# A change to a kernel

A Trainium2 kernel in raw Bass for eight cores. Each change is traced through the code before it is run; then its result is given, and at the end why.

## The inputs

From the reference program:

~~~python
kernel_name = 'mk_sandwich_d1_jaxref_2048_e48b06'
def setup_inputs(seed: int = 0):
    np.random.seed(seed)
    _w = jnp.asarray
    def _L0_attn_setup():
        import jax, jax.numpy as jnp
        import numpy as np
        DIM = 2048
        N_HEADS = 32
        N_KV_HEADS = 8
        HEAD_DIM = DIM // N_HEADS
        ROPE_BASE = 10000.0
        BATCH = 2
        SEQ = 2048
        def _rope_cos_sin(seq_len, dtype=jnp.float32):
            inv_freq = 1.0 / ROPE_BASE ** (jnp.arange(0, HEAD_DIM, 2, dtype=jnp.float32) / HEAD_DIM)
            pos = jnp.arange(seq_len, dtype=jnp.float32)
            freqs = pos[:, None] * inv_freq[None, :]
            return (jnp.cos(freqs).astype(dtype), jnp.sin(freqs).astype(dtype))
        def _apply_rope(x, cos, sin):
            cos = cos[None, None, :, :]
            sin = sin[None, None, :, :]
            x_even = x[..., ::2]
            x_odd = x[..., 1::2]
            rot_even = x_even * cos - x_odd * sin
            rot_odd = x_even * sin + x_odd * cos
            out = jnp.stack((rot_even, rot_odd), axis=-1)
            return out.reshape(x.shape)
        key = jax.random.key(seed)
        ks = jax.random.split(key, 5)
        s = 0.02
        return {'x': jax.random.normal(ks[0], (BATCH, SEQ, DIM), dtype=jnp.float32), 'wq': jax.random.normal(ks[1], (DIM, N_HEADS * HEAD_DIM), dtype=jnp.float32) * s, 'wk': jax.random.normal(ks[2], (DIM, N_KV_HEADS * HEAD_DIM), dtype=jnp.float32) * s, 'wv': jax.random.normal(ks[3], (DIM, N_KV_HEADS * HEAD_DIM), dtype=jnp.float32) * s, 'wo': jax.random.normal(ks[4], (DIM, DIM), dtype=jnp.float32) * s}
    _L0_attn_in = _L0_attn_setup()
    def _L0_ffn_setup():
        import jax, jax.numpy as jnp
        import numpy as np
        ZERO_POINT = 128.0
        def _dequant(wq, scale):
            return (wq.astype(jnp.float32) - ZERO_POINT) * scale[:, None]
        key = jax.random.key(seed)
        ks = jax.random.split(key, 7)
        H, I = (2048, 8192)
        B, S = (2, 2048)
        hidden_state = jax.random.normal(ks[0], (B, S, H), dtype=jnp.float32)
        gate_w = jax.random.randint(ks[1], (I, H), 0, 256, dtype=jnp.int32)
        up_w = jax.random.randint(ks[2], (I, H), 0, 256, dtype=jnp.int32)
        down_w = jax.random.randint(ks[3], (H, I), 0, 256, dtype=jnp.int32)
        gate_scale = jax.random.uniform(ks[4], (I,), dtype=jnp.float32) * 0.02
        up_scale = jax.random.uniform(ks[5], (I,), dtype=jnp.float32) * 0.02
        down_scale = jax.random.uniform(ks[6], (H,), dtype=jnp.float32) * 0.02
        return {'hidden_state': hidden_state, 'gate_w': gate_w, 'gate_scale': gate_scale, 'up_w': up_w, 'up_scale': up_scale, 'down_w': down_w, 'down_scale': down_scale}
    _L0_ffn_in = _L0_ffn_setup()
    _d = {
        "L0_attn_x": _L0_attn_in["x"],
        "L0_attn_wq": _L0_attn_in["wq"],
        "L0_attn_wk": _L0_attn_in["wk"],
        "L0_attn_wv": _L0_attn_in["wv"],
        "L0_attn_wo": _L0_attn_in["wo"],
        "L0_ffn_gate_w": _L0_ffn_in["gate_w"],
        "L0_ffn_gate_scale": _L0_ffn_in["gate_scale"],
        "L0_ffn_up_w": _L0_ffn_in["up_w"],
        "L0_ffn_up_scale": _L0_ffn_in["up_scale"],
        "L0_ffn_down_w": _L0_ffn_in["down_w"],
        "L0_ffn_down_scale": _L0_ffn_in["down_scale"],
    }
    _x0 = _d["L0_attn_x"]
    _d["L0_attn_x"] = jax.random.normal(jax.random.fold_in(jax.random.key(seed), 1), (4, 2048, 2048), dtype=_x0.dtype)
    del _x0
    return _d
~~~

## The kernel

This version passes the check below.

~~~python
import ml_dtypes
import numpy as np
from collections import namedtuple
from contextlib import ExitStack
import concourse.bass as bass
import concourse.mybir as mybir
from concourse.bass_utils import run_bass_kernel_spmd
F32 = mybir.dt.float32
BF16 = mybir.dt.bfloat16
I32 = mybir.dt.int32
AX = mybir.AxisListType.X
OP = mybir.AluOpType
ACT = mybir.ActivationFunctionType
DIM = 2048
SEQ = 2048
HD = 64
EPS = 1e-5
KB = 1024
NX = 16
NP = 8
NG = 8
XS = 3
FS = 5
LAG = 3
PS = 5
QOFF = 13
NST = 32 * 9
QSTART = [0, 4, 9, 13, 18, 22, 27, 31]
TRSLOT = [29, 34, 43, 47]
TRBANK = [7, 6, 6, 7]
BOUND = 8
NIB = 64
WS = 4
DS = 8
def _bank_pieces():
    def piece(cc, ch, off):
        s = max((cc // 2) * 128 + 64 * (cc % 2), ch * 512)
        return (cc, s, (ch + 1) * 512 - s, off)
    lo = [[piece(0, 0, 0)],
          [piece(1, 0, 0), piece(7, 0, 448)],
          [piece(2, 0, 0), piece(6, 0, 384)],
          [piece(3, 0, 0), piece(5, 0, 320)],
          [piece(4, 0, 256)]]
    hi = [[piece(8, 1, 0)],
          [piece(9, 1, 0), piece(15, 1, 448)],
          [piece(10, 1, 0), piece(14, 1, 384)],
          [piece(11, 1, 0), piece(13, 1, 320)],
          [piece(12, 1, 256)]]
    full = [[piece(cc, 1, 0)] for cc in range(8)]
    return [(lo[0], lo[1]), (lo[2], lo[3]), (lo[4], full[0]),
            (full[1], hi[0]), (full[2], hi[1]), (full[3], hi[2]),
            (full[4], hi[3]), (hi[4], full[5]), (full[6], full[7])]
STEPS = _bank_pieces()
STEP_COLS = [(0, 1024), (0, 1024), (256, 1024), (0, 1024), (0, 1024), (0, 1024),
             (0, 1024), (256, 1024), (0, 1024)]
STEP_MASKS = [[(0, 512, 2), (960, 64, 1)], [(0, 512, 2), (384, 448, 2)], [(256, 64, 1)],
              [(512, 64, 1)], [(512, 448, 2)], [(512, 384, 2)], [(512, 320, 2)],
              [(256, 64, 1)], []]
MASKED_STEPS = sum(1 for m in STEP_MASKS if m)
def masks_through(i):
    h, s = divmod(i, 9)
    return h * MASKED_STEPS + sum(1 for m in STEP_MASKS[:s + 1] if m)
class Ctx:
    pass
class Chain:
    def __init__(self, e, sem):
        self.e, self.sem, self.n = e, sem, 0
    def inc(self, ins):
        ins.then_inc(self.sem, 1)
        self.n += 1
    def wait(self):
        self.e.wait_ge(self.sem, self.n)
SEMS = """const_in wv_in wo_inA wo_inB dsc_in gs_in out_st
eye_rdy ln_mv ln_rstd ln_done xt_tr xt_ev k_mm v_mm k_rd k_rot v_ev kt_tr kt_ev
kn_rdy kn_t kn_diag kn_b q_mm q_rd q2_rdy c_rdy q_rot q_tr q_ev
s_mm exp_done mask_done pv_mm den_rdy att_done
o_mm o_ev o_mv o_rstd x2_add x2_mv x2_rstd l3_done l3_tr l3_evA l3_evB
wz g_mm u_mm silu_done h_done wz_d
d_mm y_mm y_ev y_mv xr_done out_add
self_dve self_act""".split()
GROUPS = [("x_in", XS), ("wk_in", 4), ("wq_in", 2), ("xo_in", 2), ("x2_st", 2),
          ("x2_in", NP), ("w_in", WS), ("wd_in", DS)]
Sems = namedtuple("Sems", SEMS + [n for n, _ in GROUPS])
def build_nc():
    nc = bass.Bass("TRN2", target_bir_lowering=False)
    c = Ctx()
    c.nc = nc
    din = lambda name, shape, dt: nc.dram_tensor(name, list(shape), dt, kind="ExternalInput").ap()
    c.xb = din("xb", [SEQ, DIM], F32)
    c.xown = din("xown", [1024, DIM], F32)
    c.wq_p = din("wq_p", [NG, 128, 4096], F32)
    c.wk_p = din("wk_p", [4, 128, 2048], F32)
    c.wv_p = din("wv_p", [4, 128, 2048], F32)
    c.wo_p = din("wo_p", [4, 128, 8192], F32)
    c.wg_p = din("wg_p", [64, 128, 2048], I32)
    c.wu_p = din("wu_p", [64, 128, 2048], I32)
    c.wd_p = din("wd_p", [4, 16, 128, 2048], I32)
    c.gsc = din("gsc", [128, 64], F32)
    c.usc = din("usc", [128, 64], F32)
    c.dsc = din("dsc", [1, 2048], F32)
    c.qcos = din("qcos", [128, 256], F32)
    c.qsin = din("qsin", [128, 256], F32)
    c.kcos = din("kcos", [128, 512], F32)
    c.ksin = din("ksin", [128, 512], F32)
    c.mask = din("mask", [128, 64], BF16)
    c.eye = din("eye", [128, 128], F32)
    c.out = nc.dram_tensor("out", [1024, DIM], F32, kind="ExternalOutput").ap()
    c.x2scr = nc.dram_tensor("x2scr", [1024, DIM], F32).ap()
    with ExitStack() as top:
        one = lambda n: top.enter_context(nc.semaphore(n))
        c.s = Sems(*[one(n) for n in SEMS],
                   *[[one(f"{n}{k}") for k in range(m)] for n, m in GROUPS])
        sb = lambda name, shape, dt: top.enter_context(nc.sbuf_tensor(name, shape, dt))
        END = 206976
        slab = sb("slab", [128, END // 2], BF16)
        def vb(off, cols, parts=128):
            return slab[0:parts, off // 2:off // 2 + cols]
        def vf(off, cols, parts=128):
            return slab[0:parts, off // 2:off // 2 + 2 * cols].bitcast(F32)
        c.kT = vb(0, 16384, 65)
        c.v = vb(32 * KB, 12288)
        c.wk = vb(56 * KB, 8192)
        c.wv = vb(72 * KB, 8192)
        c.xown_t = vb(88 * KB, 16384)
        c.xt = [vf((120 + 8 * i) * KB, 2048) for i in range(XS)]
        c.l1 = [vb((144 + 4 * i) * KB, 2048) for i in range(2)]
        c.attT = vb(120 * KB, 16384)
        c.wq = [vb((152 + 8 * i) * KB, 4096) for i in range(2)]
        c.fm = [vb((168 + 4 * i) * KB, 2048) for i in range(FS)]
        c.qT = [vb((168 + 8 * i) * KB, 4096, 65) for i in range(2)]
        c.p = [vb((184 + 2 * i) * KB, 1024) for i in range(PS)]
        c.kcos_s = vf(188 * KB, 512)
        c.ksin_s = vf(190 * KB, 512)
        c.kt4 = [vf((194 + i) * KB, 256) for i in range(4)]
        c.rden = vf(194 * KB, 1024)
        c.ones8 = vf(184 * KB, 128, 8)
        c.kdiag = vf(184 * KB + 512, 8, 8)
        c.kc = vf(184 * KB + 544, 1, 8)
        c.krot = [vb((198 + i) * KB, 512) for i in range(2)]
        c.ksq = vb(200 * KB, 512)
        c.qrot = vb(198 * KB, 264 * NP)
        c.wo = [vb((56 + 16 * i) * KB, 8192) for i in range(4)]
        c.ap = [vf((32 + 8 * i) * KB, 2048) for i in range(2)]
        c.xo = [vf(152 * KB, 2048), vf(48 * KB, 2048)]
        c.l3 = [vb((184 + 4 * i) * KB, 2048) for i in range(2)]
        c.ln3 = vb(0, 16384)
        c.hdn = vb(32 * KB, 65536)
        c.wg = [vb((160 + 8 * i) * KB, 2048) for i in range(WS)]
        c.wu = [vb((164 + 8 * i) * KB, 2048) for i in range(WS)]
        c.gs = [vb(192 * KB + KB * i, 512) for i in range(4)]
        c.wd = [vb((160 + 4 * i) * KB, 2048) for i in range(DS)]
        c.y = vb(0, 16384)
        c.dsc_b = vf(192 * KB, 2048)
        c.x2r = [vf((32 + 8 * i) * KB, 2048) for i in range(NP)]
        c.gsc_s = vf(200 * KB, 64)
        c.usc_s = vf(200 * KB + 256, 64)
        c.ystat = vf(200 * KB + 512, 8 * 24)
        c.pview = lambda i, first, dist, n: vb((184 + 2 * i) * KB + 2 * first, n * dist).rearrange(
            "p (a r) -> p a r", a=n)[:, :, 0:64]
        c.nmr = sb("nmr", [128, 2], F32)
        c.negm = sb("negm", [128, 2], F32)
        c.qt4 = sb("qt4", [128, 512], F32)
        c.qcos_s = sb("qcos_s", [128, 256], F32)
        c.qsin_s = sb("qsin_s", [128, 256], F32)
        c.eye_f = sb("eye_f", [128, 128], F32)
        c.qsq = c.eye_f[:].bitcast(BF16)
        c.eye_b = sb("eye_b", [128, 128], BF16)
        c.mask_s = sb("mask_s", [128, 64], BF16)
        c.stat6 = sb("stat6", [128, 24], F32)
        c.mv = sb("mv", [128, 4], F32)
        c.lnt = sb("lnt", [128, 2], F32)
        c.rstd = sb("rstd", [128, 2], F32)
        c.epsv = sb("epsv", [128, 1], F32)
        c.knm = sb("knm", [128, 8], F32)
        c.kn8 = sb("kn8", [128, 8], F32)
        c.kmaxb = sb("kmaxb", [128, 8], F32)
        c.q2 = sb("q2", [128, 16], F32)
        c.cg = sb("cg", [128, 16], F32)
        c.ps = [top.enter_context(nc.psum_tensor(n, [128, 1024], F32))
                for n in ("ps01", "ps23", "ps45", "ps67")]
        c.block = top.enter_context(nc.Block())
        @c.block.sync
        def _(e):
            sp_program(c, e)
        @c.block.gpsimd
        def _(e):
            pool_program(c, e)
        @c.block.tensor
        def _(e):
            pe_program(c, e)
        @c.block.scalar
        def _(e):
            act_program(c, e)
        @c.block.vector
        def _(e):
            dve_program(c, e)
    return nc
def bank(c, i, n=1, parts=128):
    return c.ps[i // 2][0:parts, (i % 2) * 512:(i % 2 + n) * 512]
def q_bank(g, p):
    return p % 4 if g == 0 else 6 + p % 2
def tr_bank(g, pp):
    return 4 + pp % 2 if g == 0 else TRBANK[pp]
def q_slot(g, p):
    return 36 * (g - 1) - QOFF + QSTART[p]
def tr_slot(g, pp):
    return 36 * (g - 1) - QOFF + TRSLOT[pp]
def unit(ib, hf):
    return ib + 2 * hf if ib < 2 else 2 * ib + hf
UNITS = [(0, 0), (1, 0), (0, 1), (1, 1)] + [(ib, hf) for ib in range(2, NIB) for hf in range(2)]
DBANK = [0, 2, 4, 6, 1, 3, 5, 7]
DREADY = [125, 125, 126, 126, 127, 127, 128, 128]
def last_pv(h, ch):
    return h * 9 + (2 if ch == 0 else 8)
def sp_program(c, e):
    s = c.s
    e.dma_start(out=c.xt[0], in_=c.xb[0:128, :]).then_inc(s.x_in[0], 16)
    e.dma_start(out=c.eye_f[:], in_=c.eye).then_inc(s.const_in, 16)
    e.dma_start(out=c.xt[1], in_=c.xb[128:256, :]).then_inc(s.x_in[1], 16)
    e.dma_start(out=c.kcos_s, in_=c.kcos).then_inc(s.const_in, 16)
    e.dma_start(out=c.ksin_s, in_=c.ksin).then_inc(s.const_in, 16)
    e.dma_start(out=c.qcos_s[:], in_=c.qcos).then_inc(s.const_in, 16)
    e.dma_start(out=c.qsin_s[:], in_=c.qsin).then_inc(s.const_in, 16)
    e.dma_start(out=c.mask_s[:], in_=c.mask).then_inc(s.const_in, 16)
    for t in range(2, NX):
        if t >= XS:
            e.wait_ge(s.ln_done, t - XS + 1)
        e.dma_start(out=c.xt[t % XS], in_=c.xb[t * 128:(t + 1) * 128, :]).then_inc(s.x_in[t % XS], 16)
    e.wait_ge(s.q_mm, 7 * NP)
    e.dma_start(out=c.xo[0], in_=c.xown[0:128, :]).then_inc(s.xo_in[0], 16)
    e.wait_ge(s.pv_mm, NST)
    e.dma_start(out=c.xo[1], in_=c.xown[128:256, :]).then_inc(s.xo_in[1], 16)
    for p in range(NP):
        e.wait_ge(s.x2_add, p + 1)
        e.dma_start(out=c.x2scr[p * 128:(p + 1) * 128, :], in_=c.ap[p % 2]).then_inc(s.x2_st[p % 2], 16)
        if p + 2 < NP:
            e.dma_start(out=c.xo[p % 2], in_=c.xown[(p + 2) * 128:(p + 3) * 128, :]).then_inc(s.xo_in[p % 2], 16)
    e.wait_ge(s.h_done, 2 * NIB)
    e.dma_start(out=c.dsc_b, in_=c.dsc.partition_broadcast(128)).then_inc(s.dsc_in, 16)
    e.wait_ge(s.x2_st[0], 4 * 16)
    e.wait_ge(s.x2_st[1], 4 * 16)
    e.wait_ge(s.d_mm, 3 * 15 + 8)
    for p in range(NP):
        e.dma_start(out=c.x2r[p], in_=c.x2scr[p * 128:(p + 1) * 128, :]).then_inc(s.x2_in[p], 16)
    for p in range(NP):
        for hf in range(2):
            e.wait_ge(s.out_add, 2 * p + hf + 1)
            e.dma_start(out=c.out[p * 128:(p + 1) * 128, hf * 1024:(hf + 1) * 1024],
                        in_=c.x2r[p][:, hf * 1024:(hf + 1) * 1024]).then_inc(s.out_st, 16)
    e.wait_ge(s.out_st, 2 * NP * 16)
def pool_program(c, e):
    s = c.s
    for k in range(4):
        e.dma_start(out=c.wk[:, k * 2048:(k + 1) * 2048], in_=c.wk_p[k]).then_inc(s.wk_in[k], 16)
    for k in range(4):
        e.dma_start(out=c.wv[:, k * 2048:(k + 1) * 2048], in_=c.wv_p[k]).then_inc(s.wv_in, 16)
    for g in range(NG):
        if g >= 2:
            e.wait_ge(s.q_mm, (g - 1) * NP)
        e.dma_start(out=c.wq[g % 2], in_=c.wq_p[g]).then_inc(s.wq_in[g % 2], 16)
        if g == 3:
            for k in range(2):
                e.dma_start(out=c.wo[k], in_=c.wo_p[k]).then_inc(s.wo_inA, 16)
    e.wait_ge(s.q_mm, NG * NP)
    for k in range(2, 4):
        e.dma_start(out=c.wo[k], in_=c.wo_p[k]).then_inc(s.wo_inB, 16)
    e.dma_start(out=c.wg[0], in_=c.wg_p[0]).then_inc(s.w_in[0], 16)
    e.dma_start(out=c.wu[0], in_=c.wu_p[0]).then_inc(s.w_in[0], 16)
    e.wait_ge(s.s_mm, NST)
    for ib in range(1, 3):
        e.dma_start(out=c.wg[ib], in_=c.wg_p[ib]).then_inc(s.w_in[ib], 16)
        e.dma_start(out=c.wu[ib], in_=c.wu_p[ib]).then_inc(s.w_in[ib], 16)
    e.wait_ge(s.q_tr, NG * 4)
    e.dma_start(out=c.gsc_s, in_=c.gsc).then_inc(s.gs_in, 16)
    e.dma_start(out=c.usc_s, in_=c.usc).then_inc(s.gs_in, 16)
    for ib in range(3, NIB):
        if ib == 3:
            e.wait_ge(s.l3_tr, NP)
        if ib >= WS:
            e.wait_ge(s.u_mm, unit(ib - WS, 1) + 1)
        e.dma_start(out=c.wg[ib % WS], in_=c.wg_p[ib]).then_inc(s.w_in[ib % WS], 16)
        e.dma_start(out=c.wu[ib % WS], in_=c.wu_p[ib]).then_inc(s.w_in[ib % WS], 16)
    for gi in range(64):
        if gi < DS:
            e.wait_ge(s.u_mm, unit(NIB - WS + gi // 2, 1) + 1)
        elif (gi - DS) % 16 == 15:
            e.wait_ge(s.y_mm, 8 * ((gi - DS) // 16 + 1))
        else:
            e.wait_ge(s.d_mm, gi - DS + 1 - (gi - DS) // 16)
        e.dma_start(out=c.wd[gi % DS], in_=c.wd_p[gi // 16, gi % 16]).then_inc(s.wd_in[gi % DS], 16)
def pe_program(c, e):
    s = c.s
    def xt_tr(t):
        e.wait_ge(s.ln_done, t + 1)
        if t >= 1:
            e.wait_ge(s.xt_ev, t)
        for dm in range(16):
            ins = e.transpose(bank(c, 0, 2).bitcast(BF16)[:, dm * 128:(dm + 1) * 128],
                              c.l1[t % 2][:, dm * 128:(dm + 1) * 128], c.eye_b[:])
        ins.then_inc(s.xt_tr, 1)
    def k_mm(t):
        e.wait_ge(s.xt_ev, t + 1)
        if t >= 2:
            e.wait_ge(s.k_rd, t - 1)
        for dm in range(16):
            if t == 0 and dm % 4 == 0:
                e.wait_ge(s.wk_in[dm // 4], 16)
            ins = e.matmul(bank(c, 2 + t % 2), c.fm[t % FS][:, dm * 128:(dm + 1) * 128],
                           c.wk[:, dm * 512:(dm + 1) * 512], start=(dm == 0), stop=(dm == 15))
        ins.then_inc(s.k_mm, 1)
    def v_mm(t):
        if t == 0:
            e.wait_ge(s.wv_in, 64)
        if t >= 2:
            e.wait_ge(s.v_ev, t - 1)
        for dm in range(16):
            ins = e.matmul(bank(c, 4 + t % 2), c.fm[t % FS][:, dm * 128:(dm + 1) * 128],
                           c.wv[:, dm * 512:(dm + 1) * 512], start=(dm == 0), stop=(dm == 15))
        ins.then_inc(s.v_mm, 1)
    def kt_tr(t):
        e.wait_ge(s.k_rot, t + 1)
        if t >= 1:
            e.wait_ge(s.kt_ev, t)
        for h in range(8):
            ins = e.transpose(bank(c, 6, parts=64).bitcast(BF16)[:, h * 128:(h + 1) * 128],
                              c.krot[t % 2][:, h * 64:(h + 1) * 64], c.eye_b[:])
        ins.then_inc(s.kt_tr, 1)
    e.wait_ge(s.eye_rdy, 1)
    xt_tr(0)
    for t in range(4):
        xt_tr(t + 1)
        k_mm(t)
    for t in range(4):
        kt_tr(t)
        v_mm(t)
    for t in range(4, NX):
        if t + 1 < NX:
            xt_tr(t + 1)
        k_mm(t)
        if t >= 5:
            kt_tr(t - 1)
        v_mm(t)
    kt_tr(NX - 1)
    def q_mms(g, p, lo, hi):
        if lo == 0:
            e.wait_ge(s.wq_in[g % 2], 16 * (g // 2 + 1))
            if g == 0:
                e.wait_ge(s.xt_ev, NX)
                e.wait_ge(s.k_rd, NX)
                if p >= 4:
                    e.wait_ge(s.q_rd, p - 3)
            else:
                e.wait_ge(s.q_rd, g * NP + p - 1)
                if g == 1 and p == 0:
                    e.wait_ge(s.kt_ev, NX)
                if p == 7:
                    e.wait_ge(s.q_ev, g * 4 + 1)
                elif g > 1 and p in (0, 2, 3):
                    e.wait_ge(s.q_ev, (g - 1) * 4 + (2, 0, 3, 4)[p])
        for dm in range(lo, hi):
            ins = e.matmul(bank(c, q_bank(g, p))[:, 0:256],
                           c.xown_t[:, dm * 1024 + p * 128:dm * 1024 + (p + 1) * 128],
                           c.wq[g % 2][:, dm * 256:(dm + 1) * 256], start=(dm == 0), stop=(dm == 15))
        if hi == 16:
            ins.then_inc(s.q_mm, 1)
    def q_trs(g, pp):
        e.wait_ge(s.q_rot, g * 2 + pp // 2 + 1)
        if g == 0:
            e.wait_ge(s.v_ev, NX)
            if pp >= 2:
                e.wait_ge(s.q_ev, pp - 1)
        else:
            e.wait_ge(s.q_rd, min(g * NP + (6, 7, 9, 10)[pp], NG * NP))
            e.wait_ge(s.q_ev, g * 4 + pp)
        b = bank(c, tr_bank(g, pp), parts=65).bitcast(BF16)
        for pl in range(2):
            for hh in range(4):
                q0 = (2 * pp + pl) * 264 + hh * 66
                ins = e.transpose(b[:, hh * 256 + pl * 128:hh * 256 + (pl + 1) * 128],
                                  c.qrot[:, q0:q0 + 65], c.eye_b[:])
        ins.then_inc(s.q_tr, 1)
    q_mms(0, 0, 0, 16)
    e.wait_ge(s.kn_rdy, 1)
    e.matmul(bank(c, 7, parts=8)[:, 0:128], c.knm[:], c.eye_f[:], start=True, stop=True).then_inc(s.kn_t, 1)
    q_mms(0, 1, 0, 16)
    e.wait_ge(s.kn_diag, 1)
    e.matmul(bank(c, 7)[:, 0:8], c.ones8[:], c.kdiag[:], start=True, stop=True).then_inc(s.kn_b, 1)
    for p in range(2, NP):
        q_mms(0, p, 0, 16)
    q_trs(0, 0)
    q_trs(0, 1)
    def scores(i):
        h, st = divmod(i, 9)
        g = h // 4
        if st == 0:
            e.wait_ge(s.q_ev, g * 4 + 2)
        if st == 2:
            e.wait_ge(s.q_ev, g * 4 + 4)
        if i < 2:
            e.wait_ge(s.kt_ev, NX)
            e.wait_ge(s.q_rd, NP)
        else:
            e.wait_ge(s.exp_done, i - 1)
        for b in range(2):
            for cc, q0, n, off in STEPS[st][b]:
                ins = e.matmul(bank(c, 2 * (i % 2) + b)[:, off:off + n],
                               c.kT[:, g * 2048 + cc * 128:g * 2048 + (cc + 1) * 128],
                               c.qT[g % 2][:, (h % 4) * 1024 + q0:(h % 4) * 1024 + q0 + n],
                               start=True, stop=True, skip_group_check=True)
        ins.then_inc(s.s_mm, 1)
    def values(i):
        h, st = divmod(i, 9)
        g = h // 4
        e.wait_ge(s.exp_done, i + 1)
        if STEP_MASKS[st]:
            e.wait_ge(s.mask_done, masks_through(i))
        if i == 0:
            e.wait_ge(s.v_ev, NX)
        for b in range(2):
            for cc, q0, n, off in STEPS[st][b]:
                ch = q0 // 512
                if cc == 0 and h >= 1:
                    e.wait_ge(s.att_done, 2 * (h - 1) + ch + 1)
                vcol = cc * 768 + (g // 2) * 192 + (g % 2) * 64
                ins = e.matmul(bank(c, 4 + ch)[:, q0 - ch * 512:q0 - ch * 512 + n],
                               c.v[:, vcol:vcol + 128],
                               c.p[i % PS][:, b * 512 + off:b * 512 + off + n],
                               start=(cc == 0), stop=(cc == (4 if ch == 0 else 7)),
                               skip_group_check=True)
        ins.then_inc(s.pv_mm, 1)
    for i in range(-QOFF, NST + LAG):
        if 0 <= i < NST:
            scores(i)
        if i == -QOFF + 6:
            q_trs(0, 2)
            q_trs(0, 3)
        if i >= LAG:
            values(i - LAG)
        for g in range(1, NG):
            for pp in range(4):
                if i == tr_slot(g, pp):
                    q_trs(g, pp)
            for p in range(NP):
                k = i - q_slot(g, p)
                if 0 <= k < 4:
                    q_mms(g, p, 4 * k, 4 * k + 4)
    def l3_tr(p):
        e.wait_ge(s.l3_done, p + 1)
        if p == 0:
            e.wait_ge(s.q_ev, NG * 4)
        else:
            e.wait_ge(s.l3_evA, p)
            e.wait_ge(s.l3_evB, p)
        for dm in range(16):
            ins = e.transpose(bank(c, 6, 2).bitcast(BF16)[:, dm * 128:(dm + 1) * 128],
                              c.l3[p % 2][:, dm * 128:(dm + 1) * 128], c.eye_b[:])
        ins.then_inc(s.l3_tr, 1)
    def o_mm(p, j, dm):
        return e.matmul(bank(c, (p * 4 + j) % 6), c.attT[:, dm * 1024 + p * 128:dm * 1024 + (p + 1) * 128],
                        c.wo[j][:, dm * 512:(dm + 1) * 512], start=(dm == 0), stop=(dm == 15),
                        skip_group_check=True)
    e.wait_ge(s.wo_inA, 32)
    e.wait_ge(s.wo_inB, 32)
    e.wait_ge(s.exp_done, NST)
    e.wait_ge(s.att_done, 60)
    for j in range(4):
        for dm in range(15):
            o_mm(0, j, dm)
    e.wait_ge(s.att_done, 64)
    for j in range(4):
        o_mm(0, j, 15).then_inc(s.o_mm, 1)
    for p in range(1, NP):
        for j in range(4):
            if p * 4 + j >= 6:
                e.wait_ge(s.o_ev, p * 4 + j - 5)
            for dm in range(16):
                ins = o_mm(p, j, dm)
            ins.then_inc(s.o_mm, 1)
        l3_tr(p - 1)
    def gate_mm(ib, hf):
        e.wait_ge(s.wz, 2 * ib + 1)
        if ib >= 2:
            e.wait_ge(s.silu_done, unit(ib - 2, hf) + 1)
        for dm in range(16):
            ins = e.matmul(bank(c, hf * 4 + ib % 2), c.wg[ib % WS][:, dm * 128:(dm + 1) * 128],
                           c.ln3[:, dm * 1024 + hf * 512:dm * 1024 + (hf + 1) * 512],
                           start=(dm == 0), stop=(dm == 15))
        ins.then_inc(s.g_mm, 1)
    def up_mm(ib, hf):
        e.wait_ge(s.wz, 2 * ib + 2)
        if ib >= 2:
            e.wait_ge(s.h_done, unit(ib - 2, hf) + 1)
        for dm in range(16):
            ins = e.matmul(bank(c, hf * 4 + 2 + ib % 2), c.wu[ib % WS][:, dm * 128:(dm + 1) * 128],
                           c.ln3[:, dm * 1024 + hf * 512:dm * 1024 + (hf + 1) * 512],
                           start=(dm == 0), stop=(dm == 15))
        ins.then_inc(s.u_mm, 1)
    e.wait_ge(s.l3_evA, 4)
    e.wait_ge(s.l3_evB, 4)
    e.wait_ge(s.o_ev, 31)
    gate_mm(0, 0)
    up_mm(0, 0)
    e.wait_ge(s.o_ev, 32)
    gate_mm(1, 0)
    l3_tr(NP - 1)
    up_mm(1, 0)
    e.wait_ge(s.l3_evA, NP)
    e.wait_ge(s.l3_evB, NP)
    for ib, hf in UNITS[2:]:
        gate_mm(ib, hf)
        up_mm(ib, hf)
    def d_mm(hq, tt, ic):
        return e.matmul(bank(c, DBANK[tt]), c.hdn[:, ic * 1024 + tt * 128:ic * 1024 + (tt + 1) * 128],
                        c.wd[(hq * 16 + ic // 4) % DS][:, (ic % 4) * 512:(ic % 4 + 1) * 512],
                        start=(ic == 0), stop=(ic == 63), skip_group_check=True)
    for hq in range(4):
        e.wait_ge(s.wz_d, hq * 16 + 1)
        for tt in range(8):
            if hq == 0:
                e.wait_ge(s.h_done, DREADY[tt])
            else:
                e.wait_ge(s.y_ev, (hq - 1) * 8 + tt + 1)
            for ic in range(4):
                ins = d_mm(hq, tt, ic)
        ins.then_inc(s.d_mm, 1)
        for icg in range(1, 15 if hq < 3 else 8):
            e.wait_ge(s.wz_d, hq * 16 + icg + 1)
            for ic in range(4 * icg, 4 * icg + 4):
                for tt in range(8):
                    ins = d_mm(hq, tt, ic)
            ins.then_inc(s.d_mm, 1)
        if hq < 3:
            e.wait_ge(s.wz_d, hq * 16 + 16)
            for tt in range(8):
                for ic in range(60, 64):
                    ins = d_mm(hq, tt, ic)
                ins.then_inc(s.y_mm, 1)
        else:
            e.wait_ge(s.wz_d, 64)
            for tt in range(8):
                for ic in range(32, 64):
                    ins = d_mm(hq, tt, ic)
                ins.then_inc(s.y_mm, 1)
def _preload_set(c, e, funcs):
    from concourse.hw_specs import get_activation_tables
    for idx, fns in enumerate(get_activation_tables(c.nc.m.arch).values()):
        if all(f in fns for f in funcs):
            return e.add_instruction(mybir.InstLoadActFuncSet(
                name=c.nc.get_next_instruction_name(),
                act_func_set_id=idx, ins=[], outs=[]))
    raise ValueError(f"no activation set contains {funcs}")
def act_program(c, e):
    s = c.s
    own = Chain(e, s.self_act)
    def inv_sqrt(k):
        own.inc(e.activation(out=c.lnt[:, k:k + 1], in_=c.mv[:, 2 * k + 1:2 * k + 2], func=ACT.Ln,
                             bias=c.epsv[:, 0:1], scale=1.0))
        own.wait()
        return e.activation(out=c.rstd[:, k:k + 1], in_=c.lnt[:, k:k + 1], func=ACT.Exp,
                            bias=0.0, scale=-0.5)
    _preload_set(c, e, [ACT.Exp, ACT.Ln])
    def rstd(t):
        e.wait_ge(s.ln_mv, t + 1)
        inv_sqrt(t % 2).then_inc(s.ln_rstd, 1)
    def xt_ev(t):
        e.wait_ge(s.xt_tr, t + 1)
        if t >= FS:
            e.wait_ge(s.v_mm, t - FS + 1)
        src = bank(c, 0, 2).bitcast(BF16)
        e.copy(out=c.fm[t % FS][:], in_=src)
        e.copy(out=c.xown_t.rearrange("p (d o) -> p d o", d=16)[:, :, t * 64:(t + 1) * 64],
               in_=src.rearrange("p (d o) -> p d o", d=16)[:, :, 0:64]).then_inc(s.xt_ev, 1)
    def v_ev(t):
        e.wait_ge(s.v_mm, t + 1)
        dst = c.v[:, t * 768:(t + 1) * 768].rearrange("p (j r) -> p j r", j=4)
        src = bank(c, 4 + t % 2).rearrange("p (j r) -> p j r", j=4)
        e.copy(out=dst[:, :, 0:64], in_=src[:, :, 0:64])
        e.copy(out=dst[:, :, 128:192], in_=src[:, :, 64:128]).then_inc(s.v_ev, 1)
    def kt_ev(t):
        e.wait_ge(s.kt_tr, t + 1)
        e.copy(out=c.kT.rearrange("p (h k) -> p h k", h=8)[0:64, :, t * 128:(t + 1) * 128],
               in_=bank(c, 6, parts=64).bitcast(BF16).rearrange("p (h k) -> p h k", h=8)).then_inc(s.kt_ev, 1)
    e.wait_ge(s.eye_rdy, 1)
    rstd(0)
    for t in range(5):
        rstd(t + 1)
        xt_ev(t)
    for t in range(4):
        kt_ev(t)
        v_ev(t)
    for t in range(4, NX):
        if t + 2 < NX:
            rstd(t + 2)
        if t + 1 < NX:
            xt_ev(t + 1)
        if t >= 5:
            kt_ev(t - 1)
        v_ev(t)
    kt_ev(NX - 1)
    def bound(g, hf):
        e.wait_ge(s.q2_rdy, g * 2 + hf + 1)
        own.inc(e.activation(out=c.cg[:], in_=c.cg[:], func=ACT.Ln, bias=c.epsv[:, 0:1], scale=1.0))
        own.wait()
        e.activation(out=c.cg[:], in_=c.cg[:], func=ACT.Exp, bias=0.0, scale=0.5).then_inc(s.c_rdy, 1)
    def exps(i):
        c0, c1 = STEP_COLS[i % 9]
        e.wait_ge(s.s_mm, i + 1)
        if i >= PS:
            e.wait_ge(s.pv_mm, i - PS + 1)
        e.activation(out=c.p[i % PS][:, c0:c1], in_=bank(c, 2 * (i % 2), 2)[:, c0:c1], func=ACT.Exp,
                     bias=0.0, scale=1.0).then_inc(s.exp_done, 1)
    def inv_den(h, ch):
        odd = (h // 4) % 2
        nr, dr = odd * 64, (1 - odd) * 64
        den = bank(c, 4 + ch)[dr:dr + 64, :]
        e.wait_ge(s.pv_mm, last_pv(h, ch) + 1)
        own.inc(e.activation(out=den, in_=den, func=ACT.Ln, bias=0.0, scale=1.0))
        own.wait()
        if h >= 1:
            e.wait_ge(s.att_done, 2 * (h - 1) + ch + 1)
        e.activation(out=c.rden[nr:nr + 64, ch * 512:(ch + 1) * 512], in_=den, func=ACT.Exp,
                     bias=0.0, scale=-1.0).then_inc(s.den_rdy, 1)
    bound(0, 0)
    bound(0, 1)
    for i in range(-QOFF, NST + LAG):
        for g in range(1, NG):
            for hf in range(2):
                if i == q_slot(g, 4 * hf + 3) + BOUND:
                    bound(g, hf)
        if 0 <= i < NST:
            exps(i)
        for ch in range(2):
            h, st = divmod(i - LAG, 9)
            if i >= LAG and st == (2, 8)[ch]:
                inv_den(h, ch)
    def l3_ev(p):
        e.wait_ge(s.l3_tr, p + 1)
        e.copy(out=c.ln3.rearrange("p (d o) -> p d o", d=16)[:, 0:8, p * 128:(p + 1) * 128],
               in_=bank(c, 6).bitcast(BF16).rearrange("p (d o) -> p d o", d=8)).then_inc(s.l3_evA, 1)
    for p in range(NP):
        for j in range(4):
            e.wait_ge(s.o_mm, p * 4 + j + 1)
            if p >= 2 and j == 0:
                e.wait_ge(s.x2_st[p % 2], 16 * (p // 2))
            e.copy(out=c.ap[p % 2][:, j * 512:(j + 1) * 512], in_=bank(c, (p * 4 + j) % 6)).then_inc(s.o_ev, 1)
        e.wait_ge(s.o_mv, p + 1)
        inv_sqrt(0).then_inc(s.o_rstd, 1)
        if p >= 1:
            l3_ev(p - 1)
        e.wait_ge(s.x2_mv, p + 1)
        inv_sqrt(1).then_inc(s.x2_rstd, 1)
    _preload_set(c, e, [ACT.Silu])
    for u, (ib, hf) in enumerate(UNITS):
        if u == 0:
            e.wait_ge(s.gs_in, 32)
        e.wait_ge(s.g_mm, u + 1)
        if u >= 4:
            e.wait_ge(s.h_done, u - 3)
        e.activation(out=c.gs[u % 4][:], in_=bank(c, hf * 4 + ib % 2), func=ACT.Silu, bias=0.0,
                     scale=c.gsc_s[:, ib:ib + 1]).then_inc(s.silu_done, 1)
        if u == 0:
            l3_ev(NP - 1)
    _preload_set(c, e, [ACT.Exp, ACT.Ln])
    for tt in range(NP):
        k = tt % 2
        e.wait_ge(s.y_mv, tt + 1)
        own.inc(inv_sqrt(k))
        own.wait()
        own.inc(e.activation(out=c.nmr[:, k:k + 1], in_=c.negm[:, k:k + 1], func=ACT.Identity,
                             bias=0.0, scale=c.rstd[:, k:k + 1]))
        e.wait_ge(s.x2_in[tt], 16)
        own.wait()
        for hf in range(2):
            half = c.x2r[tt][:, hf * 1024:(hf + 1) * 1024]
            e.activation(out=half, in_=half, func=ACT.Identity, bias=c.nmr[:, k:k + 1],
                         scale=1.0).then_inc(s.xr_done, 1)
def dve_program(c, e):
    s = c.s
    own = Chain(e, s.self_dve)
    e.memset(c.epsv[:], EPS)
    e.memset(c.knm[:], 0.0)
    e.memset(c.kT[64:65, :], 1.0)
    e.memset(c.v.rearrange("p (a r) -> p a r", r=192)[:, :, 64:128], 1.0)
    e.wait_ge(s.const_in, 96)
    e.tensor_copy(out=c.eye_b[:], in_=c.eye_f[:]).then_inc(s.eye_rdy, 1)
    def stats(t):
        e.wait_ge(s.x_in[t % XS], 16 * (t // XS + 1))
        if t >= 1:
            e.wait_ge(s.ln_mv, t)
        for q in range(4):
            ins = e.bn_stats(out=c.stat6[:, q * 6:(q + 1) * 6], in_=c.xt[t % XS][:, q * 512:(q + 1) * 512])
        own.inc(ins)
        own.wait()
        e.bn_aggr(out=c.mv[:, 2 * (t % 2):2 * (t % 2) + 2], in_=c.stat6[:]).then_inc(s.ln_mv, 1)
    def norm(t):
        k = t % 2
        e.wait_ge(s.ln_rstd, t + 1)
        if t >= 2:
            e.wait_ge(s.xt_tr, t - 1)
        e.tensor_scalar(out=c.l1[k][:], in0=c.xt[t % XS][:], scalar1=c.mv[:, 2 * k:2 * k + 1],
                        scalar2=c.rstd[:, k:k + 1], op0=OP.subtract, op1=OP.mult).then_inc(s.ln_done, 1)
    def rope(src, nh, cos, sin, tmp, dst, rd):
        sv = src.rearrange("p (h j two) -> p h j two", h=nh, two=2)
        cb = cos[:, None, :].broadcast_to((128, nh, 32))
        sb = sin[:, None, :].broadcast_to((128, nh, 32))
        own.wait()
        e.tensor_tensor(out=tmp[0], in0=sv[:, :, :, 0], in1=cb, op=OP.mult)
        e.tensor_tensor(out=tmp[1], in0=sv[:, :, :, 1], in1=sb, op=OP.mult)
        e.tensor_tensor(out=tmp[2], in0=sv[:, :, :, 0], in1=sb, op=OP.mult)
        e.tensor_tensor(out=tmp[3], in0=sv[:, :, :, 1], in1=cb, op=OP.mult).then_inc(rd[0], 1)
        e.wait_ge(rd[0], rd[1])
        e.tensor_tensor(out=dst[:, :, 0:32], in0=tmp[0], in1=tmp[1], op=OP.subtract)
        return e.tensor_tensor(out=dst[:, :, 32:64], in0=tmp[2], in1=tmp[3], op=OP.add)
    def k_rope(t):
        e.wait_ge(s.k_mm, t + 1)
        if t >= 2:
            e.wait_ge(s.kt_tr, t - 1)
        dst = c.krot[t % 2].rearrange("p (h r) -> p h r", h=8)
        rope(bank(c, 2 + t % 2), 8, c.kcos_s[:, t * 32:(t + 1) * 32], c.ksin_s[:, t * 32:(t + 1) * 32],
             [x.rearrange("p (h j) -> p h j", h=8) for x in c.kt4], dst, (s.k_rd, t + 1)).then_inc(s.k_rot, 1)
        e.wait_ge(s.k_rot, t + 1)
        own.inc(e.tensor_tensor(out=c.ksq[:], in0=c.krot[t % 2][:], in1=c.krot[t % 2][:], op=OP.mult))
        own.wait()
        own.inc(e.reduce_sum(out=c.kn8[:], in_=c.ksq.rearrange("p (h r) -> p h r", h=8), axis=AX))
        own.wait()
        ins = e.tensor_tensor(out=c.knm[:], in0=c.knm[:], in1=c.kn8[:], op=OP.max)
        if t < NX - 1:
            own.inc(ins)
        else:
            ins.then_inc(s.kn_rdy, 1)
    stats(0)
    for t in range(NX):
        if t + 1 < NX:
            stats(t + 1)
        norm(t)
        if t >= 2:
            k_rope(t - 2)
    k_rope(NX - 2)
    k_rope(NX - 1)
    def q_rope(g, p):
        e.wait_ge(s.q_mm, g * NP + p + 1)
        if g >= 1:
            e.wait_ge(s.q_tr, (g - 1) * 4 + p // 2 + 1)
        dst = c.qrot[:, p * 264:(p + 1) * 264].rearrange("p (h r) -> p h r", h=4)[:, :, 0:64]
        own.inc(rope(bank(c, q_bank(g, p))[:, 0:256], 4, c.qcos_s[:, p * 32:(p + 1) * 32],
                     c.qsin_s[:, p * 32:(p + 1) * 32],
                     [c.qt4[:, 128 * k:128 * (k + 1)].rearrange("p (h j) -> p h j", h=4) for k in range(4)],
                     dst, (s.q_rd, g * NP + p + 1)))
        own.wait()
        sq = c.qsq.rearrange("p (h r) -> p h r", h=4)
        own.inc(e.tensor_tensor(out=sq, in0=dst, in1=dst, op=OP.mult))
        own.wait()
        own.inc(e.reduce_sum(out=c.q2[:, (p % 4) * 4:(p % 4) * 4 + 4], in_=sq, axis=AX))
        if p % 4 == 3:
            own.wait()
            if g * 2 + p // 4 >= 1:
                e.wait_ge(s.q_rot, g * 2 + p // 4)
            e.tensor_scalar(out=c.cg[:], in0=c.q2[:], scalar1=c.kmaxb[:, g:g + 1], scalar2=None,
                            op0=OP.mult).then_inc(s.q2_rdy, 1)
    def q_bound(g, hf):
        e.wait_ge(s.c_rdy, g * 2 + hf + 1)
        dst = c.qrot[:, hf * 1056:(hf + 1) * 1056].rearrange("p (a r) -> p a r", r=66)[:, :, 64]
        e.tensor_scalar(out=dst, in0=c.cg[:], scalar1=-1.0, scalar2=None, op0=OP.mult).then_inc(s.q_rot, 1)
    def q_ev(g, pp):
        e.wait_ge(s.q_tr, g * 4 + pp + 1)
        if g >= 2:
            e.wait_ge(s.s_mm, 36 * (g - 1))
        e.tensor_copy(out=c.qT[g % 2].rearrange("p (h q) -> p h q", h=4)[:, :, pp * 256:(pp + 1) * 256],
                      in_=bank(c, tr_bank(g, pp), parts=65).bitcast(BF16).rearrange("p (h q) -> p h q", h=4)
                      ).then_inc(s.q_ev, 1)
    e.memset(c.ones8[:], 1.0)
    e.wait_ge(s.kn_t, 1)
    own.inc(e.reduce_max(out=c.kc[:], in_=bank(c, 7, parts=8)[:, 0:128], axis=AX))
    own.wait()
    e.tensor_scalar(out=c.kdiag[:], in0=c.eye_f[0:8, 0:8], scalar1=c.kc[:, 0:1], scalar2=None,
                    op0=OP.mult).then_inc(s.kn_diag, 1)
    q_rope(0, 0)
    e.wait_ge(s.kn_b, 1)
    own.inc(e.tensor_copy(out=c.kmaxb[:], in_=bank(c, 7)[:, 0:8]))
    for p in range(1, 5):
        q_rope(0, p)
    q_bound(0, 0)
    for p in range(5, NP):
        q_rope(0, p)
    q_bound(0, 1)
    q_ev(0, 0)
    q_ev(0, 1)
    def masks(i):
        st = i % 9
        if not STEP_MASKS[st]:
            return
        e.wait_ge(s.exp_done, i + 1)
        for first, dist, n in STEP_MASKS[st]:
            view = c.pview(i % PS, first, dist, n)
            ins = e.tensor_tensor(out=view, in0=view,
                                  in1=c.mask_s[:, None, :].broadcast_to((128, n, 64)), op=OP.mult)
        ins.then_inc(s.mask_done, 1)
    def att(h, ch):
        nr = ((h // 4) % 2) * 64
        r0 = (h % 2) * 64
        e.wait_ge(s.den_rdy, 2 * h + ch + 1)
        e.tensor_tensor(out=c.attT[r0:r0 + 64, (h // 2) * 1024 + ch * 512:(h // 2) * 1024 + (ch + 1) * 512],
                        in0=bank(c, 4 + ch)[nr:nr + 64, :], in1=c.rden[nr:nr + 64, ch * 512:(ch + 1) * 512],
                        op=OP.mult).then_inc(s.att_done, 1)
    for i in range(-QOFF, NST + LAG + 1):
        if 1 <= i <= NST:
            masks(i - 1)
        for ch in range(2):
            h, st = divmod(i - 1 - LAG, 9)
            if i - 1 >= LAG and st == (2, 8)[ch]:
                att(h, ch)
        if i == -QOFF + 7:
            q_ev(0, 2)
            q_ev(0, 3)
        for g in range(1, NG):
            for pp in range(4):
                if i == tr_slot(g, pp) + 1:
                    q_ev(g, pp)
            for hf in range(2):
                if i == q_slot(g, 4 * hf + 3) + BOUND + 1:
                    q_bound(g, hf)
            for p in range(NP):
                if i == q_slot(g, p) + 4:
                    q_rope(g, p)
    def aggr(k):
        own.wait()
        return e.bn_aggr(out=c.mv[:, 2 * k:2 * k + 2], in_=c.stat6[:])
    def l3_ev(p):
        e.wait_ge(s.l3_tr, p + 1)
        e.tensor_copy(out=c.ln3.rearrange("p (d o) -> p d o", d=16)[:, 8:16, p * 128:(p + 1) * 128],
                      in_=bank(c, 7).bitcast(BF16).rearrange("p (d o) -> p d o", d=8)).then_inc(s.l3_evB, 1)
    def zero_point(w):
        return e.tensor_scalar(out=w[:], in0=w[:], scalar1=-128.0, scalar2=None, op0=OP.add)
    def wz(ib):
        e.wait_ge(s.w_in[ib % WS], 32 * (ib // WS + 1))
        zero_point(c.wg[ib % WS]).then_inc(s.wz, 1)
        zero_point(c.wu[ib % WS]).then_inc(s.wz, 1)
    for p in range(NP):
        a = c.ap[p % 2]
        for j in range(4):
            e.wait_ge(s.o_ev, p * 4 + j + 1)
            ins = e.bn_stats(out=c.stat6[:, j * 6:(j + 1) * 6], in_=a[:, j * 512:(j + 1) * 512])
        own.inc(ins)
        aggr(0).then_inc(s.o_mv, 1)
        if p >= 1:
            l3_ev(p - 1)
        e.wait_ge(s.o_rstd, p + 1)
        own.inc(e.tensor_scalar(out=a[:], in0=a[:], scalar1=c.mv[:, 0:1], scalar2=c.rstd[:, 0:1],
                                op0=OP.subtract, op1=OP.mult))
        e.wait_ge(s.xo_in[p % 2], 16 * (p // 2 + 1))
        own.wait()
        e.tensor_tensor(out=a[:], in0=a[:], in1=c.xo[p % 2][:], op=OP.add).then_inc(s.x2_add, 1)
        e.wait_ge(s.x2_add, p + 1)
        for j in range(4):
            ins = e.bn_stats(out=c.stat6[:, j * 6:(j + 1) * 6], in_=a[:, j * 512:(j + 1) * 512])
        own.inc(ins)
        aggr(1).then_inc(s.x2_mv, 1)
        e.wait_ge(s.x2_rstd, p + 1)
        if p >= 2:
            e.wait_ge(s.l3_tr, p - 1)
        e.tensor_scalar(out=c.l3[p % 2][:], in0=a[:], scalar1=c.mv[:, 2:3], scalar2=c.rstd[:, 1:2],
                        op0=OP.subtract, op1=OP.mult).then_inc(s.l3_done, 1)
        if 4 <= p < 7:
            wz(p - 4)
    def wzd(gi):
        e.wait_ge(s.wd_in[gi % DS], 16 * (gi // DS + 1))
        zero_point(c.wd[gi % DS]).then_inc(s.wz_d, 1)
    for u, (ib, hf) in enumerate(UNITS):
        if hf == 0 and 2 <= ib < NIB - 1:
            wz(ib + 1)
        if (ib, hf) == (NIB - 1, 0):
            for gi in range(4):
                wzd(gi)
        if (ib, hf) == (NIB - 1, 1):
            wzd(4)
            wzd(5)
        if u == 0:
            e.wait_ge(s.gs_in, 32)
            e.wait_ge(s.x2_st[0], 64)
            e.wait_ge(s.x2_st[1], 64)
        e.wait_ge(s.silu_done, u + 1)
        e.wait_ge(s.u_mm, u + 1)
        e.scalar_tensor_tensor(out=c.hdn[:, ib * 1024 + hf * 512:ib * 1024 + (hf + 1) * 512],
                               in0=bank(c, hf * 4 + 2 + ib % 2), scalar=c.usc_s[:, ib:ib + 1],
                               in1=c.gs[u % 4][:], op0=OP.mult, op1=OP.mult).then_inc(s.h_done, 1)
        if u == 0:
            l3_ev(NP - 1)
    def y_ev(hq, tt):
        e.wait_ge(s.y_mm, hq * 8 + tt + 1)
        e.tensor_tensor(out=c.y[:, tt * 2048 + hq * 512:tt * 2048 + (hq + 1) * 512], in0=bank(c, DBANK[tt]),
                        in1=c.dsc_b[:, hq * 512:(hq + 1) * 512], op=OP.mult).then_inc(s.y_ev, 1)
    def y_stats(hq, tt):
        return e.bn_stats(out=c.ystat[:, tt * 24 + hq * 6:tt * 24 + hq * 6 + 6],
                          in_=c.y[:, tt * 2048 + hq * 512:tt * 2048 + (hq + 1) * 512])
    def y_out(tt):
        for hf in range(2):
            half = c.x2r[tt][:, hf * 1024:(hf + 1) * 1024]
            e.wait_ge(s.xr_done, 2 * tt + hf + 1)
            e.scalar_tensor_tensor(out=half, in0=c.y[:, tt * 2048 + hf * 1024:tt * 2048 + (hf + 1) * 1024],
                                   scalar=c.rstd[:, tt % 2:tt % 2 + 1], in1=half,
                                   op0=OP.mult, op1=OP.add).then_inc(s.out_add, 1)
    ahead = 6
    e.wait_ge(s.dsc_in, 16)
    for hq in range(3):
        for gi in range(ahead, min(64, hq * 16 + 20)):
            wzd(gi)
        ahead = hq * 16 + 20
        for tt in range(8):
            y_ev(hq, tt)
        e.wait_ge(s.y_ev, hq * 8 + 8)
        for tt in range(8):
            own.inc(y_stats(hq, tt))
    for gi in range(ahead, 64):
        wzd(gi)
    for tt in range(NP):
        k = tt % 2
        y_ev(3, tt)
        e.wait_ge(s.y_ev, 25 + tt)
        own.inc(y_stats(3, tt))
        own.wait()
        own.inc(e.bn_aggr(out=c.mv[:, 2 * k:2 * k + 2], in_=c.ystat[:, tt * 24:(tt + 1) * 24]))
        own.wait()
        e.tensor_scalar(out=c.negm[:, k:k + 1], in0=c.mv[:, 2 * k:2 * k + 1], scalar1=-1.0, scalar2=None,
                        op0=OP.mult).then_inc(s.y_mv, 1)
        if tt >= 1:
            y_out(tt - 1)
    y_out(NP - 1)
def make_in_maps(x, wq, wk, wv, wo, gw, gscale, uw, uscale, dw, dscale):
    common = {}
    common["wq_p"] = np.ascontiguousarray(
        wq.reshape(16, 128, 8, 256).transpose(2, 1, 0, 3).reshape(8, 128, 4096))
    common["wk_p"] = np.ascontiguousarray(
        wk.reshape(4, 4, 128, 512).transpose(0, 2, 1, 3).reshape(4, 128, 2048))
    common["wv_p"] = np.ascontiguousarray(
        wv.reshape(4, 4, 128, 512).transpose(0, 2, 1, 3).reshape(4, 128, 2048))
    common["wo_p"] = np.ascontiguousarray(
        wo.reshape(16, 128, 4, 512).transpose(2, 1, 0, 3).reshape(4, 128, 8192))
    wgT = np.ascontiguousarray(gw.T)
    wuT = np.ascontiguousarray(uw.T)
    common["wg_p"] = np.ascontiguousarray(
        wgT.reshape(16, 128, 64, 128).transpose(2, 1, 0, 3).reshape(64, 128, 2048))
    common["wu_p"] = np.ascontiguousarray(
        wuT.reshape(16, 128, 64, 128).transpose(2, 1, 0, 3).reshape(64, 128, 2048))
    wdT = np.ascontiguousarray(dw.T)
    common["wd_p"] = np.ascontiguousarray(
        wdT.reshape(16, 4, 128, 4, 512).transpose(3, 0, 2, 1, 4).reshape(4, 16, 128, 2048))
    common["gsc"] = np.ascontiguousarray(gscale.reshape(64, 128).T)
    common["usc"] = np.ascontiguousarray(uscale.reshape(64, 128).T)
    common["dsc"] = np.ascontiguousarray(dscale.reshape(1, 2048))
    common["eye"] = np.eye(128, dtype=np.float32)
    inv = (1.0 / (10000.0 ** (np.arange(0, HD, 2, dtype=np.float32) / np.float32(HD)))).astype(np.float32)
    pos = np.arange(SEQ, dtype=np.float32)
    fr = pos[:, None] * inv[None, :]
    cosf = np.cos(fr).astype(np.float32)
    sinf = np.sin(fr).astype(np.float32)
    rr = np.arange(128)
    in_maps = []
    for core in range(8):
        b, delta = core // 2, core % 2
        m = dict(common)
        perm = np.where(rr < 64, rr + 64, rr - 64) if delta else rr.copy()
        gperm = (np.arange(16)[:, None] * 128 + perm[None, :]).ravel()
        m["xb"] = np.ascontiguousarray(x[b][gperm])
        ownrows = (np.arange(16)[:, None] * 128 + delta * 64 + np.arange(64)[None, :]).ravel()
        m["xown"] = np.ascontiguousarray(x[b][ownrows])
        pp = np.arange(8)[None, :]
        posq = (2 * pp + (rr[:, None] >= 64)) * 128 + delta * 64 + (rr[:, None] % 64)
        m["qcos"] = np.ascontiguousarray((cosf[posq] / 8.0).astype(np.float32).reshape(128, 256))
        m["qsin"] = np.ascontiguousarray((sinf[posq] / 8.0).astype(np.float32).reshape(128, 256))
        post = np.arange(16)[None, :] * 128 + perm[:, None]
        m["kcos"] = np.ascontiguousarray(cosf[post].astype(np.float32).reshape(128, 512))
        m["ksin"] = np.ascontiguousarray(sinf[post].astype(np.float32).reshape(128, 512))
        qrel = delta * 64 + np.arange(64)
        mask = (perm[:, None] <= qrel[None, :]).astype(np.float32)
        m["mask"] = mask.astype(ml_dtypes.bfloat16)
        in_maps.append(m)
    return in_maps
def kernel(L0_attn_x, L0_attn_wq, L0_attn_wk, L0_attn_wv, L0_attn_wo,
           L0_ffn_gate_w, L0_ffn_gate_scale, L0_ffn_up_w, L0_ffn_up_scale,
           L0_ffn_down_w, L0_ffn_down_scale):
    x = np.asarray(L0_attn_x, dtype=np.float32)
    in_maps = make_in_maps(x,
                           np.asarray(L0_attn_wq, np.float32),
                           np.asarray(L0_attn_wk, np.float32),
                           np.asarray(L0_attn_wv, np.float32),
                           np.asarray(L0_attn_wo, np.float32),
                           np.asarray(L0_ffn_gate_w, np.int32),
                           np.asarray(L0_ffn_gate_scale, np.float32),
                           np.asarray(L0_ffn_up_w, np.int32),
                           np.asarray(L0_ffn_up_scale, np.float32),
                           np.asarray(L0_ffn_down_w, np.int32),
                           np.asarray(L0_ffn_down_scale, np.float32))
    nc = build_nc()
    res = run_bass_kernel_spmd(nc, in_maps, core_ids=list(range(8)))
    out = np.empty((4, SEQ, DIM), dtype=np.float32)
    for core in range(8):
        b, delta = core // 2, core % 2
        ownrows = (np.arange(16)[:, None] * 128 + delta * 64 + np.arange(64)[None, :]).ravel()
        out[b][ownrows] = res.results[core]["out"]
    return out
~~~

## The check

Each version is built for the chip and then run in the instruction-level simulator with its race detector on. The run must end, and the outputs must be finite and agree with the reference within bounds. A version can fail by a data race, a semaphore race, a deadlock, NaN or inf, wrong values, a read of memory that it has not written, or a refusal by the build. The simulator fills memory that was never written with NaN and refuses most reads of bytes that still belong to an earlier tile.

## Change 1, to the kernel above

~~~diff
--- before.py
+++ after.py
@@ -254,18 +254,39 @@
         e.dma_start(out=c.wk[:, k * 2048:(k + 1) * 2048], in_=c.wk_p[k]).then_inc(s.wk_in[k], 16)
     for k in range(4):
         e.dma_start(out=c.wv[:, k * 2048:(k + 1) * 2048], in_=c.wv_p[k]).then_inc(s.wv_in, 16)
-    for g in range(NG):
+    def wq_load(g):
         if g >= 2:
             e.wait_ge(s.q_mm, (g - 1) * NP)
         e.dma_start(out=c.wq[g % 2], in_=c.wq_p[g]).then_inc(s.wq_in[g % 2], 16)
         if g == 3:
             for k in range(2):
                 e.dma_start(out=c.wo[k], in_=c.wo_p[k]).then_inc(s.wo_inA, 16)
-    e.wait_ge(s.q_mm, NG * NP)
-    for k in range(2, 4):
-        e.dma_start(out=c.wo[k], in_=c.wo_p[k]).then_inc(s.wo_inB, 16)
-    e.dma_start(out=c.wg[0], in_=c.wg_p[0]).then_inc(s.w_in[0], 16)
-    e.dma_start(out=c.wu[0], in_=c.wu_p[0]).then_inc(s.w_in[0], 16)
+    def wo_load():
+        e.wait_ge(s.q_mm, NG * NP)
+        for k in range(2, 4):
+            e.dma_start(out=c.wo[k], in_=c.wo_p[k]).then_inc(s.wo_inB, 16)
+        e.dma_start(out=c.wg[0], in_=c.wg_p[0]).then_inc(s.w_in[0], 16)
+        e.dma_start(out=c.wu[0], in_=c.wu_p[0]).then_inc(s.w_in[0], 16)
+    def masks(i):
+        st = i % 9
+        if not STEP_MASKS[st]:
+            return
+        e.wait_ge(s.exp_done, i + 1)
+        for first, dist, n in STEP_MASKS[st]:
+            view = c.pview(i % PS, first, dist, n)
+            ins = e.tensor_tensor(out=view, in0=view,
+                                  in1=c.mask_s[:, None, :].broadcast_to((128, n, 64)), op=OP.mult)
+        ins.then_inc(s.mask_done, 1)
+    for g in range(3):
+        wq_load(g)
+    e.wait_ge(s.const_in, 96)
+    for i in range(NST):
+        masks(i)
+        for g in range(3, NG):
+            if i == q_slot(g - 2, NP - 1) + 6:
+                wq_load(g)
+        if i == q_slot(NG - 1, NP - 1) + 6:
+            wo_load()
     e.wait_ge(s.s_mm, NST)
     for ib in range(1, 3):
         e.dma_start(out=c.wg[ib], in_=c.wg_p[ib]).then_inc(s.w_in[ib], 16)
@@ -785,16 +806,6 @@
     q_bound(0, 1)
     q_ev(0, 0)
     q_ev(0, 1)
-    def masks(i):
-        st = i % 9
-        if not STEP_MASKS[st]:
-            return
-        e.wait_ge(s.exp_done, i + 1)
-        for first, dist, n in STEP_MASKS[st]:
-            view = c.pview(i % PS, first, dist, n)
-            ins = e.tensor_tensor(out=view, in0=view,
-                                  in1=c.mask_s[:, None, :].broadcast_to((128, n, 64)), op=OP.mult)
-        ins.then_inc(s.mask_done, 1)
     def att(h, ch):
         nr = ((h // 4) % 2) * 64
         r0 = (h % 2) * 64
@@ -803,8 +814,6 @@
                         in0=bank(c, 4 + ch)[nr:nr + 64, :], in1=c.rden[nr:nr + 64, ch * 512:(ch + 1) * 512],
                         op=OP.mult).then_inc(s.att_done, 1)
     for i in range(-QOFF, NST + LAG + 1):
-        if 1 <= i <= NST:
-            masks(i - 1)
         for ch in range(2):
             h, st = divmod(i - 1 - LAG, 9)
             if i - 1 >= LAG and st == (2, 8)[ch]:
~~~

### Trace

1. Hunks in order.
 - Pool, first part: the `for g in range(NG)` body becomes `wq_load(g)`, and the `q_mm >= 64` block becomes `wo_load()`. `masks(i)` is added on Pool. Three `wq_load` calls, then `wait_ge(s.const_in, 96)`, then a loop over 288 steps that calls `masks`, the remaining `wq_load`s and `wo_load`. Touches p[0..4], mask_s, wq, wo, wg[0], wu[0], and semaphores exp_done, mask_done, q_mm, const_in, wq_in, wo_inA, wo_inB, w_in[0].
 - DVE, second part: the definition of `masks` goes.
 - DVE, third part: the call `masks(i - 1)` goes, and with it the DVE waits on exp_done.

2. Operand legality on Pool. `e.tensor_tensor(out=view, in0=view, in1=c.mask_s[:, None, :].broadcast_to(...))` has only SBUF operands, bf16, with partitions on dim 0. The Trainium skill's PSUM page bars GpSimd from PSUM; none is touched here. The largest view is `pview(k, 384, 448, 2)`, which selects columns 384..447 and 832..895, inside the 1024 columns of one p slot; `(512, 448, 2)` ends at 1023. Elementwise in place at the same offsets is harmless.

3. Does Pool read mask_s before it is loaded? const_in is raised by eye, kcos, ksin, qcos, qsin and mask: 6 × 16 = 96. Pool's `wait_ge(s.const_in, 96)` is met only when all six have landed, and no other increment exists.

4. Read after write of p. `masks(i)` waits `exp_done >= i + 1`; ACT increments it on the exp that writes p[i % 5]. For i = 0: columns 0..1023 written, then Pool masks 0..63, 512..575 and 960..1023. For step 2 the exp writes 256..1023 and the mask touches 256..319. Every masked column was written.

5. Two instructions, one increment. In steps 0 and 1 only the last `ins` raises mask_done. Could it fire before the first instruction's writes land? GpSimd is described as strict FIFO per Q7 core, with an instruction's completion joined over all eight cores and its writes drained. Each core therefore ends the earlier share before the later one. The two views are disjoint and neither reads what a different core wrote, so the warning about consecutive Pool instructions on different partitions does not bite.

6. Readers of the masked p. `values(i)` waits `mask_done >= masks_through(i)`. MASKED_STEPS is 8; i = 0 gives 1, i = 7 gives 8, i = 8 has no mask, i = 9 gives 9, i = 286 gives 256. Pool emits 32 × 8 = 256 increments in that order and is now the sole incrementer. The counts agree.

7. Reuse of a p slot. `exps(i)` waits `pv_mm >= i - 4`, so the exp into p[i % 5] follows values(i - 5), which had waited for the mask of i - 5. ACT is thus ordered after Pool through PE.

8. Can Pool's blocking loads deadlock the masks? `q_slot(g-2, 7) + 6` is 36(g-3) - 13 + 31 + 6 = 36(g-3) + 24: trips 24, 60, 96, 132, 168 for g = 3..7, and 240 for wo_load. All lie within 0..287, so each load happens once. At i = 24, wq_load(3) waits q_mm ≥ 16. The last matmul of q_mms(1, 7) is issued at PE trip 18 + 3 = 21, whose values(18) needs masks only up to 18. Pool has already passed masks(24), hence exp_done ≥ 25 and scores(24) done, which PE runs after trip 21. At 240, q_mm 64 comes from trip 237. No cycle appears. The consumer of wq_load(3) is q_slot(3, 0) = 59; the load needs only masks up to 24, so PE waiting there cannot stall it. At i = 168, wq_load(7)'s consumer is at 36·6 - 13 = 203.

9. Before the loop, wq_load(2) waits q_mm ≥ 8, and all eight group-0 matmuls are issued before scores(0), needing wq_load(0) only. That closes the prologue.

10. Memory overwritten by the moved loads. wq[g % 2] is overwritten after q_mm ≥ 8(g-1), that is, after group g - 2 read it. wo[0..1] at 56..88 KB lies over wk and wv, whose last PE reads precede group 0. wo[2..3] at 88..120 KB lies over xown_t, free at q_mm 64. wg[0]/wu[0] at 160..168 KB lie over wq[1], same wait. The waits moved along with the DMAs.

11. Waits lost on DVE: only exp_done. Does other DVE work lean on it? q_rope waits q_mm and q_tr before writing qrot; q_bound waits c_rdy; q_ev waits q_tr and, for g ≥ 2, `s_mm >= 36 * (g - 1)` before overwriting qT; att waits den_rdy. Each names its own producer. The cg write waits q_rot.

12. Did PE use mask_done as evidence that other DVE work was over? Banks 4 and 5 hold group-0 transposes read by q_ev(0, 2) and q_ev(0, 3). values(0) runs at PE trip 3, after scores(2) with `wait_ge(s.q_ev, g * 4 + 4)`. The v ones-memset precedes eye_rdy on DVE. Banks 6 and 7 are guarded by q_rd and q_ev in q_mms and q_trs. Nothing hung on mask_done.

13. Late reuse of p's bytes, formerly same-engine for DVE: l3[0] and l3[1] at 184..192 KB are written by DVE over p[0..3]. Chain: Pool mask → mask_done → PE values → o_mm → ACT o_ev → DVE bn_stats and l3. gs on p[4]'s bytes comes later through g_mm. wg[3] at 184 KB waits `l3_tr >= 8`. Early aliases of p (ones8, kdiag, kcos_s) are settled before scores, through kn_diag and k_rot, and Pool enters only after exp_done.

14. Pool and DVE share an SBUF port pair, an exclusive lock; this costs time and changes no value.

15. Weighing: no fault is found. The riskiest new access is Pool's in-place write to p[i % 5], closed before it by `e.wait_ge(s.exp_done, i + 1)` and after it by `e.wait_ge(s.mask_done, masks_through(i))`. The deadlock risk of the interleaved loads closes on the trip numbers 24 against 21 and 240 against 237 for the loads' own waits, and 24 against 59 and 168 against 203 for their consumers. The forecast is a pass.

Verdict before the run: it passes the check (chance of passing: 92 in 100).

### Result

The version passed the check. It also gave the right result on a Trainium2 chip.

## Why change 1 passed

A near version deadlocked:

~~~text
DeadlockException: Deadlock detected!
simulate(): machine quiescent with 5 timeline(s) still parked — deadlock:
  Core 0: PL waits for ACT, ACT waits for PE, PE waits for PL.
  Core 0: PL is stuck at I-216 (EventSemaphore, just before kernel.py:277): exp_done (Sem132) is 24 and must be >= 25. ACT I-13879 (Activation, kernel.py:631) would add 1, but comes 2 instructions after I-13877, where ACT is stuck; 263 more instructions would add to it.
[cut]
~~~

From that version to this one:

~~~diff
--- before.py
+++ after.py
@@ -278,11 +278,11 @@
                                   in1=c.mask_s[:, None, :].broadcast_to((128, n, 64)), op=OP.mult)
         ins.then_inc(s.mask_done, 1)
-    wq_load(0)
-    wq_load(1)
+    for g in range(3):
+        wq_load(g)
     e.wait_ge(s.const_in, 96)
     for i in range(NST):
         masks(i)
-        for g in range(2, NG):
-            if i == q_slot(g - 1, NP - 1) + 6:
+        for g in range(3, NG):
+            if i == q_slot(g - 2, NP - 1) + 6:
                 wq_load(g)
         if i == q_slot(NG - 1, NP - 1) + 6:
~~~

The easiest place to break was the slot of each blocking weight load among Pool's masks. Pool runs in order, so a load placed after `masks(24)` first needs `exp_done` 25, hence `scores(24)` on PE.

In the near version `wq_load(2)` came at `q_slot(1, NP - 1) + 6` = 24. Its reader, `q_mms(2, 0)`, runs at PE trip `q_slot(2, 0)` = 23 and waits `wq_in[0]` >= 32. PE stops there before `scores(24)`, ACT before the exp of step 24, and Pool at `exp_done`. The message gives that cycle (PL, ACT, PE) and `exp_done` at 24 with 25 needed. The printed part says that PE waits for PL without naming the semaphore, and the code leaves only `wq_in[0]`: between `scores(23)` and `scores(24)` PE asks Pool for `mask_done` through step 20, which Pool has passed, and for that load.

This version issues loads 0 to 2 ahead of the masks. Load 2 needs only `q_mm` >= 8, which group 0 supplies before any score. For g >= 3, `if i == q_slot(g - 2, NP - 1) + 6:` gives trip 36(g-3)+24, against the reader at 36(g-3)+59: 35 trips of room. The load's own wait is met at trip 36(g-3)+21.

The deciding rule comes from the code: a load must not sit behind a mask of a step that PE reaches only after using that load. The data stay ordered by `exp_done` before the mask and `mask_done` after it.

The trace in hindsight. Step 8 decided it, with step 9 for the prologue: it set load 3 at trip 24 against its consumer at 59, load 7 at 168 against 203, and `q_mm` 16 at trip 21. These recount correctly.

Step 9 is false in "needing wq_load(0) only": the group-0 matmuls also wait `xt_ev` and `k_rd` at 16, and `q_rd` from p = 4, and `k_rd` rests on the earlier `wk_in` loads. None of these needs load 2, so the conclusion stands. Step 2 is wrong to call `pview(k, 384, 448, 2)` the largest view: `(0, 512, 2)` selects as many columns over a wider span. Its bound of column 1023 holds.

The pass settles the doubts over deadlock and mask ordering in the simulator; the chip run gave the right result. No step rested on left-out lines.

To carry over. When compute that waits on a consumer's progress moves onto a queue that also issues blocking loads, compare for every load the trip that each wait ahead of it needs with the trip at which the consumer stops for that load, the first load in the loop included.
